# Causal multi-head attention and top-two mixture-of-experts with a shared expert

A Trainium2 kernel in raw Bass, and a series of changes to it. Each change is traced through the code, then its result is given.

The kernel projects eight sequence blocks to queries, keys and values, runs causal attention with a softmax that takes its row maxima from a first pass, and routes each token to two of eight experts beside a shared expert. The PE issues all matmuls into eight PSUM banks; ACT and DVE empty and reduce them, Pool masks the exponentials in SBUF, and SP moves rows by DMA. Block 0's first pass is unrolled ahead of the loop: `max_unit` fills a bank, `reduce_unit` takes its maxima, and `score_unit` and `exp_unit` follow. `proj_bank`, bank 7, carries the projections, the value transposes and the expert counts in turn. Counting semaphores order the engines, and each engine issues its own stream in program order.

## The inputs

The reference program's inputs, by name, type and shape:

~~~text
L0_attn_x: float32 [8, 512, 128]
L0_attn_W1: float32 [128, 384]
L0_attn_b1: float32 [384]
L0_attn_Wp: float32 [128, 128]
L0_attn_bp: float32 [128]
L0_ffn_gate_w: float32 [8, 128]
L0_ffn_expert_gate: float32 [8, 352, 128]
L0_ffn_expert_up: float32 [8, 352, 128]
L0_ffn_expert_down: float32 [8, 128, 352]
L0_ffn_shared_gate: float32 [352, 128]
L0_ffn_shared_up: float32 [352, 128]
L0_ffn_shared_down: float32 [128, 352]
~~~

## The kernel

This version passes the check below. Parts that the changes do not touch are left out, as marked.

~~~python
from contextlib import ExitStack
import concourse.bass as bass
from concourse import mybir
F32 = mybir.dt.float32
F32R = mybir.dt.float32r
BF16 = mybir.dt.bfloat16
I32 = mybir.dt.int32
U32 = mybir.dt.uint32
ALU = mybir.AluOpType
ACT = mybir.ActivationFunctionType
AX = mybir.AxisListType
P = 128
E = 128
B, S = 8, 512
T = B * S
H = 16
D = E // H
NB = S // P
NT = T // P
HG = 4
NG = H // HG
NX = 8
F = 352
FC = 3
FR = F - 2 * P
NTILE = 2 * T // P + NX
SLOTS = NTILE * P
NPAIR = NTILE // 2
PR = 2 * P
SCALE = float(D) ** -0.5
EPS = 1e-5
NEG = -1.0e30
NU = 11
ST_KB = [0, 0, 0, 0, 1, 1, 1, 1, 2, 2, 3]
ST_HEADS = [[0], [1], [2], [3], [0], [1], [2], [3], [0, 1], [2, 3], [0, 1, 2, 3]]
MX_QB = [0, 1, 1, 2, 2, 2, 2, 3, 3, 3, 3]
MX_HEADS = [[0, 1, 2, 3], [0, 1], [2, 3], [0], [1], [2], [3], [0], [1], [2], [3]]
UB = NG * NU
AHEAD = NU + 6
AV_UNITS = [4, 8, 10, 11]
PRIME_AO, PRIME_T, PRIME_F, PRIME_ATOUT = 2, 2, 1, 1
def attention_moe_kernel(nc, x, w_qkv, b_qkv, w_out, b_out, gate_w, e_gu, e_down, s_gu, s_down, out):
    x_tok = x.rearrange("b s e -> (b s) e")
    out_tok = out.rearrange("b s e -> (b s) e")
    q_rows = nc.dram_tensor("q_rows", [H, 3 * D, S], F32, kind="Internal").ap()
    k_rows = nc.dram_tensor("k_rows", [H, 3 * D, S], F32, kind="Internal").ap()
    sorted_x = nc.dram_tensor("sorted_x", [SLOTS, E], F32, kind="Internal").ap()
    sorted_y = nc.dram_tensor("sorted_y", [SLOTS, E], F32, kind="Internal").ap()
    att_T = nc.dram_tensor("att_T", [B, E, S], F32, kind="Internal").ap()
    with ExitStack() as ctx:
        def sb(name, shape, dt=F32, stack=ctx):
            return stack.enter_context(nc.sbuf_tensor(name, shape, dt))
        def ps(name, shape, stack=ctx):
            return stack.enter_context(nc.psum_tensor(name, shape, F32))
        def sem(name):
            return ctx.enter_context(nc.semaphore(name))
# ... lines 57 to 122 left out
        first.close()
        probs = sb("probs", [P, NU, S], F32, attn)
        attn.close()
        ffn = ExitStack()
# ... lines 127 to 135 left out
        s_sig = sb("s_sig", [P, FC, S], F32, ffn)
        s_hid = [sb(f"s_hid{i}", [P, FC, S], F32, ffn) for i in range(2)]
        a_in = [sb(f"a_in{i}", [P, S], F32, ffn) for i in range(2)]
        x_in = [sb(f"x_in{i}", [P, NB, E], F32, ffn) for i in range(2)]
        resT = sb("resT", [P, S], F32, ffn)
        picked = [sb(f"picked{i}", [P, 2, NB, E], F32, ffn) for i in range(2)]
        o_sb = [sb(f"o_sb{i}", [P, NB, E], F32, ffn) for i in range(2)]
        ffn.close()
        bank = [ps(f"bank{i}", [P, S]) for i in range(8)]
        st_bank, mx_bank, av_bank = bank[0:2], bank[2:4], bank[4:6]
        row_bank, proj_bank = bank[6], bank[7]
        x_ld = [sem(f"x_ld{i}") for i in range(4)]
        w_early, w_late, egu_ld = sem("w_early"), sem("w_late"), sem("egu_ld")
        consts, cleared, ones_set = sem("consts"), sem("cleared"), sem("ones_set")
        fill_done = sem("fill_done")
        stats, std_done = sem("stats"), sem("std_done")
        vec_p, stat1, o_half = sem("vec_p"), sem("stat1"), sem("o_half")
        xn_done, xT_done, xnT_done = sem("xn_done"), sem("xT_done"), sem("xnT_done")
        lg_done, lg_kept = sem("lg_done"), sem("lg_kept")
        vec = sem("vec")
        z_ready, e_ready, hot_ready, count_done, counts_kept, base_ready, routed = (
            sem(n) for n in ("z_ready", "e_ready", "hot_ready", "count_done", "counts_kept", "base_ready", "routed"))
        scattered, columns_set, vec_r = sem("scattered"), sem("columns_set"), sem("vec_r")
        qk_proj, qk_hi, qk_split = sem("qk_proj"), sem("qk_hi"), sem("qk_split")
        q_wr, k_wr = sem("q_wr"), sem("k_wr")
        qk_ld = [sem(f"qk_ld{i}") for i in range(2)]
        v_proj, v_biased, v_tr, v_ready = sem("v_proj"), sem("v_biased"), sem("v_tr"), sem("v_ready")
        mx_done, red_done, m_tr, m_ready = sem("mx_done"), sem("red_done"), sem("m_tr"), sem("m_ready")
        m_ld = [sem(f"m_ld{g}") for g in range(NG)]
        st_done, exp_done, masked, av_done, av_out, t_done = (sem(n) for n in ("st_done", "exp_done", "masked", "av_done", "av_out", "t_done"))
        inv_done, a_done, f_done, aT_ready, aT_st = (sem(n) for n in ("inv_done", "a_done", "f_done", "aT_ready", "aT_st"))
        xg_ld = [sem(f"xg_ld{i}") for i in range(2)]
        y_st = [sem(f"y_st{i}") for i in range(2)]
        xg_tr, xgT_done, gu_done, sg_done, hid_done, hid_tr, hidT_done, y_done, y_out = (
            sem(n) for n in ("xg_tr", "xgT_done", "gu_done", "sg_done", "hid_done", "hid_tr", "hidT_done", "y_done", "y_out"))
        sgu_done, ssig_done, shid_done, res_done, res_out, o_tr, o_base, o_sum = (
            sem(n) for n in ("sgu_done", "ssig_done", "shid_done", "res_done", "res_out", "o_tr", "o_base", "o_sum"))
        s_ld = [sem(f"s_ld{i}") for i in range(2)]
        got = [sem(f"got{i}") for i in range(2)]
        o_st = [sem(f"o_st{i}") for i in range(2)]
        block = ctx.enter_context(nc.Block())
        def half(b, par, n):
            if isinstance(b, int):
                return (b + n) // 2
            return b[1] + (par + n) // 2
        def at(b, par):
            return b if isinstance(b, int) else 2 * b[1] + par
        def shift(t, par, d):
            if isinstance(t, int):
                return t + d, (t + d) % 2
            return ("r", t[1] + (par + d) // 2), (par + d) % 2
        def loads_of(t):
            return t.rearrange("(g j) r t -> j r g t", j=HG)
        @block.sync
        def _(sp):
            for i in range(4):
                n = T // 4
                sp.dma_start(x_all[:, i * NT // 4:(i + 1) * NT // 4, :],
                             x_tok[i * n:(i + 1) * n, :].rearrange("(n p) e -> p n e", p=P)).then_inc(x_ld[i], 16)
                if i == 0:
                    sp.dma_start(gate[:], gate_w).then_inc(w_early, 16)
                    sp.dma_start(wqkv[:], w_qkv).then_inc(w_early, 16)
                    sp.dma_start(bqkv[:], b_qkv).then_inc(w_early, 16)
            def constant_rows(par):
                for g in range(NG):
                    sp.dma_start(k_st[par][P - 1:P, g, :].bitcast(F32), one_row[:]).then_inc(w_late, 16)
            sp.wait_ge(ones_set, 1)
            sp.wait_ge(cleared, 1)
            constant_rows(0)
            def split_rows_out(b, par):
                n = at(b, par)
                for c, (hi, lo, rows, done) in enumerate(((q_hi, q_lo, q_rows, q_wr), (k_hi, k_lo, k_rows, k_wr))):
                    sp.wait_ge(qk_split, sp.snap(2 * n + c + 1))
                    order = (hi, hi, lo) if c == 0 else (hi, lo, hi)
                    for r in range(3):
                        sp.dma_start(rows[:, r * D:(r + 1) * D, :], order[r][:].bitcast(F32)).then_inc(done, 16)
            def split_rows_in(b, par):
                n = at(b, par)
                sp.wait_ge(q_wr, sp.snap(48 * (n + 1)))
                sp.wait_ge(k_wr, sp.snap(48 * (n + 1)))
                for j in range(HG):
                    strip = slice(32 * j, 32 * j + 3 * D)
                    sp.dma_start(q_bd[par][strip, j:H:HG, :].bitcast(F32), loads_of(q_rows)[j]).then_inc(qk_ld[par], 16)
                    sp.dma_start(k_st[par][strip, :, :].bitcast(F32), loads_of(k_rows)[j]).then_inc(qk_ld[par], 16)
            def max_row_in(b, par, g):
                n = at(b, par)
                sp.wait_ge(m_ready, sp.snap(NG * n + g + 1))
                sp.dma_start(q_bd[par][P - 1:P, HG * g:HG * (g + 1), :].bitcast(F32), m_row[g][:].bitcast(F32)).then_inc(m_ld[g], 16)
            split_rows_out(0, 0)
            sp.wait_ge(cleared, 2)
            split_rows_in(0, 0)
            half_rows = SLOTS // P // 2 * E
            sp.wait_ge(cleared, 3)
            for i in range(2):
                sp.dma_start(sorted_x.rearrange("(p k) e -> p (k e)", p=P)[:, i * half_rows:(i + 1) * half_rows],
                             q_bd[1][:, 0:half_rows // S, :].bitcast(F32).rearrange("p h s -> p (h s)")).then_inc(fill_done, 16)
            sp.wait_ge(qk_ld[0], 16 * 2 * HG)
            max_row_in(0, 0, 0)
            split_rows_out(1, 1)
            sp.wait_ge(fill_done, 32)
            split_rows_in(1, 1)
            for g in range(1, NG - 1):
                max_row_in(0, 0, g)
            constant_rows(1)
            sp.dma_start(wout[:], w_out).then_inc(w_late, 16)
            sp.dma_start(bout[:], b_out).then_inc(w_late, 16)
            sp.dma_start(sgu[:], s_gu).then_inc(w_late, 16)
            sp.dma_start(sdn[:, 0:2, :], s_down[0:2 * P, :].rearrange("(c f) e -> f c e", f=P)).then_inc(w_late, 16)
            sp.dma_start(sdn[0:FR, 2, :], s_down[2 * P:F, :]).then_inc(w_late, 16)
            def attention(b, par, more, more2):
                n = at(b, par)
                nxt, _ = shift(b, par, 1)
                nxt2, _ = shift(b, par, 2)
                max_row_in(b, par, NG - 1)
                if more:
                    max_row_in(nxt, 1 - par, 0)
                if more2:
                    sp.wait_ge(qk_ld[1 - par], sp.snap(16 * 2 * HG * (half(b, par, 1) + 1)))
                    split_rows_out(nxt2, par)
                if more:
                    max_row_in(nxt, 1 - par, 1)
                if more2:
                    sp.wait_ge(st_done, sp.snap(UB * (n + 1)))
                    split_rows_in(nxt2, par)
                if more:
                    max_row_in(nxt, 1 - par, 2)
                dst = sp.snap(n * E) if not isinstance(n, int) else n * E
                sp.wait_ge(aT_ready, sp.snap(n + 1 + PRIME_ATOUT))
                sp.dma_start(att_T.rearrange("b e s -> (b e) s")[bass.ds(dst, E), :], a_T[:]).then_inc(aT_st, 16)
            with sp.Fori(0, B // 2 - 1) as i:
                for par in range(2):
                    attention(("r", i), par, True, True)
            attention(B - 2, 0, True, False)
            sp.wait_ge(st_done, UB * (B - 1))
            sp.dma_start(egu[:], e_gu).then_inc(egu_ld, 16)
            for c in range(2):
                sp.dma_start(edn[:, :, c, :], e_down[:, c * P:(c + 1) * P, :].rearrange("x f e -> f x e")).then_inc(egu_ld, 16)
            sp.dma_start(edn[0:FR, :, 2, :], e_down[:, 2 * P:F, :].rearrange("x f e -> f x e")).then_inc(egu_ld, 16)
            attention(B - 1, 1, False, False)
            sp.wait_ge(scattered, 16 * 2 * NT)
            sp.wait_ge(f_done, B + PRIME_F)
            sp.wait_ge(aT_st, 16 * (B + 1))
            def pair_rows(t, n):
                start = sp.snap(n * PR) if not isinstance(n, int) else n * PR
                return t[bass.ds(start, PR), :].rearrange("(k p) e -> p k e", p=P)
# ... lines 281 to 297 left out
            def last_in(b, par):
                n = at(b, par)
                src = n * E if isinstance(n, int) else sp.snap(n * E)
                tok = n * S if isinstance(n, int) else sp.snap(n * S)
                sp.dma_start(a_in[par][:], att_T.rearrange("b e s -> (b e) s")[bass.ds(src, E), :]).then_inc(s_ld[par], 16)
                sp.dma_start(x_in[par][:], x_tok[bass.ds(tok, S), :].rearrange("(n p) e -> p n e", p=P)).then_inc(s_ld[par], 16)
            def last_out(b, par):
                n = at(b, par)
                tok = n * S if isinstance(n, int) else sp.snap(n * S)
                sp.wait_ge(o_sum, sp.snap(n + 1))
                sp.dma_start(out_tok[bass.ds(tok, S), :].rearrange("(n p) e -> p n e", p=P), o_sb[par][:]).then_inc(o_st[par], 16)
# ... lines 309 to 320 left out
        def _(pool):
# ... lines 322 to 336 left out
            pool.memset(ones_f[:], 1.0)
            pool.memset(ones_bf[:], 1.0).then_inc(vec_p, 1)
            pool.wait_ge(vec_p, 2)
            pool.affine_select(out=mask_qk[:], in_=mask_qk[:], compare_op=ALU.is_ge, fill=NEG, base=0,
# ... lines 341 to 351 left out
            def link(ins):
                chain[0] += 1
                ins.then_inc(vec_r, 1)
                pool.wait_ge(vec_r, chain[0])
            def over_experts(out, t, op):
                link(pool.tensor_tensor(four[:], t[:, :, 0:4], t[:, :, 4:8], op))
                link(pool.tensor_tensor(two[:], four[:, :, 0:2], four[:, :, 2:4], op))
                link(pool.tensor_tensor(out, two[:, :, 0], two[:, :, 1], op))
            def mask_block(n, g, kb):
                pool.wait_ge(exp_done, n * UB + g * NU + AV_UNITS[kb])
                first = ([0] + AV_UNITS)[kb]
                heads = len(ST_HEADS[first])
# ... lines 364 to 375 left out
            def scatter(n):
                for c in range(2):
                    pool.indirect_dma_start(sorted_x, bass.IndirectOffsetOnAxis(ap=slot_idx[:, c, n:n + 1], axis=0),
                                            xn_rows[:, n, :], None).then_inc(scattered, 16)
# ... lines 380 to 402 left out
        def _(pe):
            def project(n, c, done):
                pe.matmul(proj_bank[:], wqkv[:, c, :], xnT[:, bass.ds(n * S, S)], start=True, stop=True).then_inc(done, 1)
            def v_transposes(n):
                pe.wait_ge(v_biased, n + 1)
                for k in range(NB):
                    ins = pe.transpose(proj_bank[:, k * P:(k + 1) * P], vT[:, k * P:(k + 1) * P], ident[:])
                ins.then_inc(v_tr, 1)
            def max_unit(n, par, u):
                g, k = divmod(u, NU)
                qb, heads = MX_QB[k], MX_HEADS[k]
                w = (qb + 1) * P
                dst = mx_bank[u % 2]
                if isinstance(n, int) and n == 0:
                    dst = first_mx_bank[u % 3]
                    if u >= 3:
                        pe.wait_ge(red_done, u - 2)
                else:
                    pe.wait_ge(red_done, n * UB + u - 1)
                for i, j in enumerate(heads):
                    pe.matmul(dst[:, i * w:(i + 1) * w], q_bd[par][0:P - 1, HG * g + j, qb * P:(qb + 1) * P],
                              k_st[par][0:P - 1, g, 0:w], start=(i == 0), stop=False, skip_group_check=True)
                nh = len(heads)
                diag = dst[:, 0:nh * w].rearrange("p (h w) -> p h w", h=nh)[:, :, qb * P:w]
                pe.matmul(diag, ident_bf[:], mask_qk[:, 0:nh, :], start=False, stop=True, skip_group_check=True).then_inc(mx_done, 1)
            def max_transposes(n, g):
                pe.wait_ge(red_done, n * UB + NU * (g + 1))
                pe.transpose(row_bank[0:HG * NB, 0:P], neg_max[:, g].rearrange("p h n -> p (h n)"), ident[:]).then_inc(m_tr, 1)
            def score_unit(n, par, g, u):
                kb, heads = ST_KB[u], ST_HEADS[u]
                w = S - kb * P
                dst = st_bank[(g * NU + u) % 2]
                nh = len(heads)
                if not (isinstance(n, int) and n * UB + g * NU + u < 2):
                    pe.wait_ge(exp_done, n * UB + g * NU + u - 1)
                h0 = HG * g + heads[0]
                pe.matmul(dst[:, 0:nh * w], k_st[par][:, g, kb * P:(kb + 1) * P], q_bd[par][:, h0:h0 + nh, kb * P:S],
                          start=True, stop=True).then_inc(st_done, 1)
            def value_bundle(n, par, g, kb):
                pe.wait_ge(masked, (n * NG + g) * NB + kb + 1)
                dst = av_bank[g % 2]
                if kb == 0:
                    pe.wait_ge(av_out, n * NG + g - 1 + PRIME_AO)
                for j in range(HG):
                    u, lo = [(j, 0), (4 + j, 0), (8 + j // 2, j % 2 * 2 * P), (10, j * P)][kb]
                    w = S - kb * P
                    ins = pe.matmul(dst[32 * j:32 * j + 32, kb * P:S], v32[par][:, kb, HG * g + j, :], probs[:, u, lo:lo + w],
                                    start=(kb == 0), stop=(kb == NB - 1), skip_group_check=True)
                ins.then_inc(av_done, 1)
# ... lines 452 to 460 left out
            def to_features(n):
                pe.wait_ge(a_done, (n + 1) * NG)
                for k in range(NB):
                    ins = pe.transpose(row_bank[:, k * P:(k + 1) * P], a_tok[:, k, :], ident[:])
                ins.then_inc(f_done, 1)
            def x_transposes(b):
                pe.wait_ge(xn_done, b + 1)
                if b >= 2:
                    pe.wait_ge(xnT_done, b - 1)
                for n in range(NB):
                    ins = pe.transpose(bank[b % 2][:, n * P:(n + 1) * P], xn_rows[:, b * NB + n, :], ident[:])
                ins.then_inc(xT_done, 1)
            def router(b):
                pe.wait_ge(xnT_done, b + 1)
                for n in range(b * NB, (b + 1) * NB):
                    ins = pe.matmul(lg_bank[:, n * NX:(n + 1) * NX], xnT[:, n * P:(n + 1) * P], gate[:],
                                    start=(n == 0), stop=True, skip_group_check=True)
                ins.then_inc(lg_done, 1)
            def first_project(n, c):
                if n or c:
                    pe.wait_ge(qk_split, 2 * n + c)
                pe.wait_ge(xnT_done, n + 1)
                project(n, c, v_proj if c == 2 else qk_proj)
# ... lines 484 to 487 left out
            x_transposes(0)
            first_project(0, 0)
            x_transposes(1)
            x_transposes(2)
            first_project(0, 1)
            x_transposes(3)
            for b in range(3):
                router(b)
            for b in range(4, 6):
                x_transposes(b)
                router(b - 1)
            x_transposes(6)
            x_transposes(7)
            for b in range(5, 8):
                router(b)
            def token_counts():
                pe.wait_ge(hot_ready, 1)
                pe.wait_ge(v_ready, 1)
                all_blocks = proj_bank[:, 0:(NT + 1) * NX].rearrange("p (n x) -> p n x", x=NX)
                pe.matmul(all_blocks, before[:], hot_bf[:], start=True, stop=False, skip_group_check=True)
                for m in range(NT):
                    ins = pe.matmul(all_blocks[:, m + 1:, :], ones_bf[:], hot_bf[:, m:m + 1, :].broadcast_to([P, NT - m, NX]),
                                    start=False, stop=(m == NT - 1), skip_group_check=True)
                ins.then_inc(count_done, 1)
            pe.wait_ge(consts, 3)
            pe.wait_ge(qk_ld[0], 16 * 2 * HG)
            pe.wait_ge(w_late, 16 * NG)
            pe.wait_ge(lg_kept, 1)
            for u in range(NU):
                max_unit(0, 0, u)
            first_project(1, 0)
            max_transposes(0, 0)
            for u in range(NU, AHEAD):
                max_unit(0, 0, u)
            first_project(1, 1)
            pe.wait_ge(m_ld[0], 16)
            for u in range(NU):
                score_unit(0, 0, 0, u)
                for v in range(AHEAD + 3 * u, min(AHEAD + 3 * u + 3, UB)):
                    max_unit(0, 0, v)
                if u == 3:
                    pe.wait_ge(m_ready, 1)
                    max_transposes(0, 1)
                if u == 3:
                    pe.wait_ge(qk_split, 4)
                    project(0, 2, v_proj)
                if u == 5:
                    v_transposes(0)
                if u == 7:
                    pe.wait_ge(m_ready, 2)
                    max_transposes(0, 2)
                if u == 8:
                    pe.wait_ge(v_ready, 1)
                    value_bundle(0, 0, 0, 0)
                    token_counts()
            pe.wait_ge(m_ready, 3)
            pe.wait_ge(counts_kept, 1)
            def attention(b, par, more, more2):
                n = at(b, par)
                for k in range(NG):
                    g = (k + 1) % NG
                    sn, spar = (n, par) if g else (n + 1, 1 - par)
                    for u in range(NU):
                        if g or more:
                            if u == 0:
                                pe.wait_ge(m_ld[g], 16 * (sn + 1))
                                if g == 0:
                                    pe.wait_ge(v_ready, sn + 1)
                            score_unit(sn, spar, g, u)
                        if more:
                            if k == 0 and u == 0:
                                pe.wait_ge(qk_ld[1 - par], 16 * 2 * HG * (half(b, par, 1) + 1))
                            max_unit(n + 1, 1 - par, k * NU + u)
                        if u == 0:
                            value_bundle(n, par, k, 1)
                        if u == 1:
                            value_bundle(n, par, k, 2)
                        if u == 2:
                            value_bundle(n, par, k, 3)
                        if u == 3 and k == 0:
                            pe.wait_ge(aT_ready, n + PRIME_ATOUT)
                            max_transposes(n, NG - 1)
                        if u == 3 and k and more:
                            pe.wait_ge(a_done, n * NG + k)
                            max_transposes(n + 1, k - 1)
                        if u == 5:
                            to_tokens(n, k, more)
                        if u == 6 and (g or more):
                            value_bundle(sn, spar, g, 0)
                        if u == 8 and k == NG - 1:
                            to_features(n)
                        s = k * NU + u
                        if more and s == 4:
                            pe.wait_ge(qk_split, 2 * (n + 2))
                            project(n + 1, 2, v_proj)
                        if more and s == 8:
                            v_transposes(n + 1)
                        if more2 and s == 13:
                            pe.wait_ge(v_ready, n + 2)
                            project(n + 2, 0, qk_proj)
                        if more2 and s == 18:
                            pe.wait_ge(qk_split, 2 * (n + 2) + 1)
                            project(n + 2, 1, qk_proj)
            with pe.Fori(0, B // 2 - 1) as i:
                for par in range(2):
                    attention(("r", i), par, True, True)
            attention(B - 2, 0, True, False)
            attention(B - 1, 1, False, False)
            g_bank, u_bank = bank[0:2], bank[2:4]
            xgT_bank, hidT_bank, y_bank = bank[4], bank[5:7], bank[7]
            pe.wait_ge(aT_ready, B + PRIME_ATOUT)
            pe.wait_ge(exp_done, B * UB)
            pe.wait_ge(columns_set, 2)
            pe.wait_ge(egu_ld, 16 * 4)
            pe.wait_ge(w_late, 16 * (2 * NG + 5))
            def load_columns(step):
                clamped = "DVE clamps the expert before it multiplies"
                _, cols = nc.values_load_multi_w_load_instructions(
                    columns[0:1, bass.ds(step, 1), :].rearrange("o s c -> o (s c)"), engines=[mybir.EngineType.PE], min_val=0,
                    max_val=(NX - 1) * 2 * F, skip_runtime_bounds_check_because=clamped)
                return [c if k < 2 else nc.s_assert_within(c, 0, (NX - 1) * FC * E, skip_runtime_bounds_check_because=clamped)
                        for k, c in enumerate(cols)]
            def x_step(t, par):
                n = at(t, par)
                pe.wait_ge(xg_ld[par], 16 * (half(t, par, 0) + 1))
                for k in range(2):
                    ins = pe.transpose(xgT_bank[:, k * P:(k + 1) * P], xg[par][:, k, :], ident[:])
                ins.then_inc(xg_tr, 1)
            def gate_up(t, par, cols):
                pe.wait_ge(xgT_done, at(t, par) + 1)
                w = egu[:].rearrange("p x a f -> p (x a f)")
                for k in range(2):
                    pe.matmul(g_bank[k][:, 0:F], xgT[par][:, k, :], w[:, bass.ds(cols[k], F)], start=True, stop=True)
                    pe.matmul(u_bank[k][:, 0:F], xgT[par][:, k, :], w[:, bass.ds(cols[k] + F, F)], start=True, stop=True).then_inc(gu_done, 1)
            def down(t, par, cols):
# ... lines 623 to 627 left out
                for k in range(2):
                    for c in range(FC):
                        m = min(P, F - c * P)
                        ins = pe.matmul(y_bank[:, k * E:(k + 1) * E], hidT[par][0:m, c, k, :], w[0:m, bass.ds(cols[2 + k] + c * E, E)],
                                        start=(c == 0), stop=(c == FC - 1))
                ins.then_inc(y_done, 1)
            def hid_transposes(t, par):
                pe.wait_ge(hid_done, 2 * at(t, par) + 2)
                for k in range(2):
                    for c in range(FC):
                        m = min(P, F - c * P)
                        col = (c % 2 * 2 + k) * P
                        ins = pe.transpose(hidT_bank[c // 2][0:m, col:col + P], hid[:, k, c * P:c * P + m], ident[:])
# ... lines 641 to 703 left out
        def _(act):
            def split_high(n, c):
                dst, wr = ((q_hi, q_wr), (k_hi, k_wr))[c]
                act.wait_ge(qk_proj, 2 * n + c + 1)
                if not (isinstance(n, int) and n == 0):
                    act.wait_ge(wr, 48 * n)
                act.activation(dst[:], proj_bank[:], ACT.Identity, bias=bqkv[:, c:c + 1]).then_inc(qk_hi, 1)
            def first_std(i):
                act.wait_ge(stats, i + 1)
                q = slice(i * NT // 4, (i + 1) * NT // 4)
                act.activation(std[:, q], var[:, q], ACT.Sqrt).then_inc(std_done, 1)
            def xT_out(b):
                act.wait_ge(xT_done, b + 1)
                act.activation(xnT[:, b * S:(b + 1) * S], bank[b % 2][:], ACT.Copy).then_inc(xnT_done, 1)
            act.wait_ge(w_early, 48)
            first_std(0)
# ... lines 720 to 723 left out
            first_std(2)
            xT_out(2)
            xT_out(3)
            split_high(0, 1)
            xT_out(4)
            first_std(3)
            for b in range(5, 8):
                xT_out(b)
            act.wait_ge(lg_done, B)
            act.activation(lg[:].rearrange("p n x -> p (n x)"), bank[5][:, 0:NT * NX], ACT.Copy).then_inc(lg_kept, 1)
            act.wait_ge(z_ready, 1)
            act.activation(prob[:], logit[:], ACT.Exp).then_inc(e_ready, 1)
            split_high(1, 0)
            split_high(1, 1)
            def exp_unit(n, g, u):
                w = (S - ST_KB[u] * P) * len(ST_HEADS[u])
                act.wait_ge(st_done, n * UB + g * NU + u + 1)
                if u in (0, 4, 8, 10) and not (isinstance(n, int) and n + g == 0):
                    k = (0, 4, 8, 10).index(u)
                    act.wait_ge(av_done, (n * NG + g - 1) * NB + k + 1)
                act.activation(probs[:, u, 0:w], st_bank[(g * NU + u) % 2][:, 0:w], ACT.Exp, scale=SCALE).then_inc(exp_done, 1)
            def values_out(n, g):
                act.wait_ge(av_done, (n * NG + g + 1) * NB)
                act.wait_ge(t_done, n * NG + g - 1 + PRIME_T)
                act.activation(av_sb[g % 2][:], av_bank[g % 2][:], ACT.Copy).then_inc(av_out, 1)
            def attention(b, par, more, more2):
                n = at(b, par)
                for k in range(NG):
                    g = (k + 1) % NG
                    for u in range(NU):
                        if g or more:
                            exp_unit(n if g else n + 1, g, u)
                        if u == 3:
                            values_out(n, k)
                        s = k * NU + u
                        if more2 and s == 13:
                            split_high(n + 2, 0)
                        if more2 and s == 18:
                            split_high(n + 2, 1)
            for u in range(NU):
                exp_unit(0, 0, u)
                if u == 9:
                    act.wait_ge(count_done, 1)
                    act.activation(rank[:].rearrange("p n x -> p (n x)"), proj_bank[:, 0:(NT + 1) * NX], ACT.Copy).then_inc(counts_kept, 1)
            with act.Fori(0, B // 2 - 1) as i:
                for par in range(2):
                    attention(("r", i), par, True, True)
            attention(B - 2, 0, True, False)
            attention(B - 1, 1, False, False)
            g_bank, xgT_bank, y_bank = bank[0:2], bank[4], bank[7]
            def x_out(t, par):
                n = at(t, par)
                act.wait_ge(xg_tr, n + 1)
                if not (isinstance(n, int) and n < 2):
                    act.wait_ge(gu_done, 2 * n - 2)
                act.activation(xgT[par][:].rearrange("p k m -> p (k m)"), xgT_bank[:, 0:PR], ACT.Copy).then_inc(xgT_done, 1)
            def sigmoid_part(t, par):
                n = at(t, par)
                for k in range(2):
                    act.wait_ge(gu_done, 2 * n + k + 1)
                    if not (isinstance(n, int) and n < 1):
                        act.wait_ge(hid_done, 2 * n + k - 1)
                    act.activation(sg[:, k, :], g_bank[k][:, 0:F], ACT.Silu).then_inc(sg_done, 1)
            def result(t, par):
                n = at(t, par)
                act.wait_ge(y_done, n + 1)
                if not (isinstance(n, int) and n < 2):
                    act.wait_ge(y_st[par], 16 * half(t, par, 0))
                act.activation(y_sb[par][:].rearrange("p k e -> p (k e)"), y_bank[:, 0:2 * E], ACT.Copy).then_inc(y_out, 1)
            def expert_step(t, par, has_t, has_next, has_1):
                if has_t:
# ... lines 795 to 817 left out
            def result_out(t, par):
                n = at(t, par)
                act.wait_ge(res_done, n + 1)
                if not (isinstance(n, int) and n == 0):
                    act.wait_ge(o_tr, n)
                act.activation(resT[:], bank[6][:], ACT.Identity, bias=bout[:, 0:1]).then_inc(res_out, 1)
# ... lines 824 to 832 left out
        def _(dve):
            chain = [0]
            def link(ins):
                chain[0] += 1
                ins.then_inc(vec, 1)
                dve.wait_ge(vec, chain[0])
            dve.memset(one_row[:], 1.0).then_inc(ones_set, 1)
            link(dve.memset(columns[:], 0))
            for i, (s_, n_) in enumerate(((av_out, PRIME_AO), (t_done, PRIME_T), (f_done, PRIME_F), (aT_ready, PRIME_ATOUT), (aT_st, 16))):
                dve.memset(primed[:, i:i + 1], 0.0).then_inc(s_, n_)
            QT = NT // 4
            def block_stats(i):
                dve.wait_ge(x_ld[i], 16)
                for n in range(i * QT, (i + 1) * QT):
                    ins = dve.bn_stats(bn[:, n, :], x_all[:, n, :])
                ins.then_inc(stat1, 1)
# ... lines 849 to 855 left out
            def normal_rows(i):
# ... lines 857 to 862 left out
                for n in range(i * QT, (i + 1) * QT):
                    ins = dve.tensor_scalar(xn_rows[:, n, :], x_all[:, n, :], mv[:, n, 0:1], rstd[:, n:n + 1], ALU.subtract, ALU.mult)
                    if n % NB == NB - 1:
                        ins.then_inc(xn_done, 1)
            def split_low(n, c):
                hi, lo, wr = ((q_hi, q_lo, q_wr), (k_hi, k_lo, k_wr))[c]
                dve.wait_ge(qk_hi, 2 * n + c + 1)
                if not (isinstance(n, int) and n == 0):
                    dve.wait_ge(wr, 48 * n)
                dve.scalar_tensor_tensor(out=lo[:], in0=proj_bank[:], scalar=bqkv[:, c:c + 1], in1=hi[:].bitcast(F32),
                                         op0=ALU.add, op1=ALU.subtract).then_inc(qk_split, 1)
            def value_bias(n):
                dve.wait_ge(v_proj, n + 1)
                if not (isinstance(n, int) and n == 0):
                    dve.wait_ge(v_tr, n)
                dve.tensor_scalar(vT[:], proj_bank[:], bqkv[:, 2:3], None, ALU.add).then_inc(v_biased, 1)
            def value_rows(n, par):
                dve.wait_ge(v_tr, n + 1)
                if not (isinstance(n, int) and n < 2):
                    dve.wait_ge(av_done, (n - 1) * NG * NB)
                dve.tensor_copy(v32[par][:].rearrange("p n h c -> p (n h) c")[:, :, 0:D],
                                proj_bank[:].rearrange("p (n d) -> p n d", d=D)).then_inc(v_ready, 1)
            dve.wait_ge(w_early, 48)
            block_stats(0)
# ... lines 887 to 901 left out
            link(dve.tensor_reduce(pick[:], lg[:], AX.X, ALU.max))
            dve.tensor_tensor(logit[:], lg[:], pick[:, :, None].broadcast_to(each), ALU.subtract).then_inc(z_ready, 1)
            dve.wait_ge(consts, 3)
            dve.wait_ge(e_ready, 1)
# ... lines 906 to 908 left out
            for c in range(2):
# ... lines 910 to 915 left out
                if c == 0:
                    link(dve.scalar_tensor_tensor(out=prob[:], in0=hot[0][:], scalar=-4.0, in1=prob[:], op0=ALU.mult, op1=ALU.add))
            dve.tensor_tensor(hot_bf[:, 0:NT, :], hot[0][:], hot[1][:], ALU.add).then_inc(hot_ready, 1)
            link(dve.scalar_tensor_tensor(out=pick[:], in0=best[0][:], scalar=1e-20, in1=best[1][:], op0=ALU.add, op1=ALU.add))
            link(dve.reciprocal(pick[:], pick[:]))
            for c in range(2):
                link(dve.tensor_tensor(topw[:, c, :], best[c][:], pick[:], ALU.mult))
            def reduce_unit(n, u):
                g, k = divmod(u, NU)
                qb, heads = MX_QB[k], MX_HEADS[k]
                w, nh = (qb + 1) * P, len(heads)
                src = [bank[2], bank[3], bank[5]][u % 3] if isinstance(n, int) and n == 0 else mx_bank[u % 2]
                dve.wait_ge(mx_done, n * UB + u + 1)
                dve.tensor_reduce(neg_max[:, g, heads[0]:heads[0] + nh, qb],
                                  src[:, 0:nh * w].rearrange("p (h w) -> p h w", h=nh), AX.X, ALU.max,
                                  negate=True).then_inc(red_done, 1)
            def max_rows(n, g):
                dve.wait_ge(m_tr, n * NG + g + 1)
                if not (isinstance(n, int) and n == 0):
                    dve.wait_ge(m_ld[g], 16 * n)
                dve.tensor_copy(m_row[g][:], row_bank[0:HG * NB, 0:P]).then_inc(m_ready, 1)
            def normalise(n, g):
                dve.wait_ge(t_done, n * NG + g + 1 + PRIME_T)
                o = row_bank[:].rearrange("p (n c) -> p n c", c=32)
                dve.reciprocal(inv_sum[:], o[:, :, D]).then_inc(inv_done, 1)
                dve.wait_ge(inv_done, n * NG + g + 1)
                if g == 0:
                    dve.wait_ge(f_done, n + PRIME_F)
                dve.tensor_tensor(a_tok[:, :, g * HG * D:(g + 1) * HG * D].rearrange("p n (h d) -> p n h d", d=D),
                                  row_bank[:].rearrange("p (n h c) -> p n h c", h=HG, c=32)[:, :, :, 0:D],
                                  inv_sum[:].rearrange("p (n h) -> p n h", h=HG)[:, :, :, None].broadcast_to([P, NB, HG, D]),
                                  ALU.mult).then_inc(a_done, 1)
            for u in range(UB):
                reduce_unit(0, u)
                if u == NU - 1:
                    split_low(1, 0)
                    max_rows(0, 0)
                if u == AHEAD - 1:
                    split_low(1, 1)
                if u == AHEAD + 12:
                    max_rows(0, 1)
                    value_bias(0)
                if u == AHEAD + 18:
                    value_rows(0, 0)
            max_rows(0, 2)
            dve.wait_ge(counts_kept, 1)
            link(dve.tensor_scalar(rows_i[:], rank[:, NT, :], float(P - 1), None, ALU.add))
            link(dve.tensor_scalar(rows_i[:], rows_i[:], -P, None, ALU.bitwise_and))
            link(dve.tensor_copy(rows_f[:], rows_i[:]))
            link(dve.tensor_tensor_scan(end_row[:], ones_f[:], rows_f[:], 0.0, ALU.mult, ALU.add))
            dve.tensor_tensor(base_row[:], end_row[:], rows_f[:], ALU.subtract).then_inc(base_ready, 1)
            tiles = [1, NTILE, NX]
            link(dve.tensor_tensor(past[:], end_row[0:1, None, :].broadcast_to(tiles), tile_start[:, :, None].broadcast_to(tiles), ALU.is_le))
            link(dve.tensor_reduce(tile_f[:], past[:], AX.X, ALU.add))
            pairs = tile_f[:].rearrange("o (p k) -> o p k", k=2)
            dve.tensor_scalar(columns[:, 0:NPAIR, 0:2], pairs, float(NX - 1), float(2 * F), ALU.min, ALU.mult).then_inc(columns_set, 1)
            dve.tensor_scalar(columns[:, 2:NPAIR + 2, 2:4], pairs, float(NX - 1), float(FC * E), ALU.min, ALU.mult).then_inc(columns_set, 1)
            def attention(b, par, more, more2):
                n = at(b, par)
                for k in range(NG):
                    for u in range(NU):
                        s = k * NU + u
                        if more:
                            reduce_unit(n + 1, s)
                        if u == 3 and k == 0:
                            max_rows(n, NG - 1)
                        if u == 3 and k and more:
                            max_rows(n + 1, k - 1)
                        if u == 6:
                            normalise(n, k)
                        if more and s == 4:
                            value_bias(n + 1)
                        if more and s == 8:
                            value_rows(n + 1, 1 - par)
                        if more2 and s == 13:
                            split_low(n + 2, 0)
                        if more2 and s == 18:
                            split_low(n + 2, 1)
                        if u == 9 and k == NG - 1:
                            dve.wait_ge(f_done, n + 1 + PRIME_F)
                            dve.wait_ge(aT_st, 16 * (n + 1))
                            dve.tensor_copy(a_T[:], row_bank[:]).then_inc(aT_ready, 1)
# ... lines 998 to 1061 left out
_OUTS = [((B, S, E), "float32")]
def kernel(L0_attn_x, L0_attn_W1, L0_attn_b1, L0_attn_Wp, L0_attn_bp, L0_ffn_gate_w, L0_ffn_expert_gate,
# ... lines 1064 to 1079 left out
    for name, a in laid_out.items():
        a = np.ascontiguousarray(a)
        arrays[f"in_{name}"] = a
        args[name] = nc.dram_tensor(f"in_{name}", a.shape, mybir.dt.from_np(a.dtype), kind="ExternalInput").ap()
    (shape, dtype), = _OUTS
    out = nc.dram_tensor("out_0", shape, mybir.dt.from_np(np.dtype(dtype)), kind="ExternalOutput").ap()
# ... lines 1086 to 1089 left out
~~~

## The check

Each version is built for the chip and then run in the instruction-level simulator with its race detector on. The run must end, and the outputs must be finite and agree with the reference within bounds. A version can fail by a data race (a PSUM bank conflict among them), a semaphore race, a deadlock, NaN or inf, wrong values, a read of memory that it has not written, or a refusal by the build. The simulator fills memory that was never written with NaN and refuses most reads of bytes that still belong to an earlier tile.

## Change 1, to the kernel above

This one passes the check and is taken as given; later changes start from it.

~~~diff
--- before.py
+++ after.py
@@ -145,6 +145,7 @@
         st_bank, mx_bank, av_bank = bank[0:2], bank[2:4], bank[4:6]
         row_bank, proj_bank = bank[6], bank[7]
         x_ld = [sem(f"x_ld{i}") for i in range(4)]
+        ones_ld = [sem(f"ones_ld{i}") for i in range(2)]
         w_early, w_late, egu_ld = sem("w_early"), sem("w_late"), sem("egu_ld")
         consts, cleared, ones_set = sem("consts"), sem("cleared"), sem("ones_set")
         fill_done = sem("fill_done")
@@ -198,7 +199,7 @@
                     sp.dma_start(bqkv[:], b_qkv).then_inc(w_early, 16)
             def constant_rows(par):
                 for g in range(NG):
-                    sp.dma_start(k_st[par][P - 1:P, g, :].bitcast(F32), one_row[:]).then_inc(w_late, 16)
+                    sp.dma_start(k_st[par][P - 1:P, g, :].bitcast(F32), one_row[:]).then_inc(ones_ld[par], 16)
             sp.wait_ge(ones_set, 1)
             sp.wait_ge(cleared, 1)
             constant_rows(0)
@@ -234,9 +235,9 @@
             split_rows_out(1, 1)
             sp.wait_ge(fill_done, 32)
             split_rows_in(1, 1)
+            constant_rows(1)
             for g in range(1, NG - 1):
                 max_row_in(0, 0, g)
-            constant_rows(1)
             sp.dma_start(wout[:], w_out).then_inc(w_late, 16)
             sp.dma_start(bout[:], b_out).then_inc(w_late, 16)
             sp.dma_start(sgu[:], s_gu).then_inc(w_late, 16)
@@ -502,7 +503,7 @@
                 router(b)
             def token_counts():
                 pe.wait_ge(hot_ready, 1)
-                pe.wait_ge(v_ready, 1)
+                pe.wait_ge(qk_split, 2)
                 all_blocks = proj_bank[:, 0:(NT + 1) * NX].rearrange("p (n x) -> p n x", x=NX)
                 pe.matmul(all_blocks, before[:], hot_bf[:], start=True, stop=False, skip_group_check=True)
                 for m in range(NT):
@@ -511,12 +512,14 @@
                 ins.then_inc(count_done, 1)
             pe.wait_ge(consts, 3)
             pe.wait_ge(qk_ld[0], 16 * 2 * HG)
-            pe.wait_ge(w_late, 16 * NG)
+            pe.wait_ge(ones_ld[0], 16 * NG)
             pe.wait_ge(lg_kept, 1)
             for u in range(NU):
                 max_unit(0, 0, u)
+            max_transposes(0, 0)
+            token_counts()
+            pe.wait_ge(counts_kept, 1)
             first_project(1, 0)
-            max_transposes(0, 0)
             for u in range(NU, AHEAD):
                 max_unit(0, 0, u)
             first_project(1, 1)
@@ -599,7 +602,7 @@
             pe.wait_ge(exp_done, B * UB)
             pe.wait_ge(columns_set, 2)
             pe.wait_ge(egu_ld, 16 * 4)
-            pe.wait_ge(w_late, 16 * (2 * NG + 5))
+            pe.wait_ge(w_late, 16 * 5)
             def load_columns(step):
                 clamped = "DVE clamps the expert before it multiplies"
                 _, cols = nc.values_load_multi_w_load_instructions(
@@ -733,6 +736,8 @@
             act.activation(lg[:].rearrange("p n x -> p (n x)"), bank[5][:, 0:NT * NX], ACT.Copy).then_inc(lg_kept, 1)
             act.wait_ge(z_ready, 1)
             act.activation(prob[:], logit[:], ACT.Exp).then_inc(e_ready, 1)
+            act.wait_ge(count_done, 1)
+            act.activation(rank[:].rearrange("p n x -> p (n x)"), proj_bank[:, 0:(NT + 1) * NX], ACT.Copy).then_inc(counts_kept, 1)
             split_high(1, 0)
             split_high(1, 1)
             def exp_unit(n, g, u):
@@ -762,9 +767,6 @@
                             split_high(n + 2, 1)
             for u in range(NU):
                 exp_unit(0, 0, u)
-                if u == 9:
-                    act.wait_ge(count_done, 1)
-                    act.activation(rank[:].rearrange("p n x -> p (n x)"), proj_bank[:, 0:(NT + 1) * NX], ACT.Copy).then_inc(counts_kept, 1)
             with act.Fori(0, B // 2 - 1) as i:
                 for par in range(2):
                     attention(("r", i), par, True, True)
@@ -948,8 +950,9 @@
             for u in range(UB):
                 reduce_unit(0, u)
                 if u == NU - 1:
+                    max_rows(0, 0)
+                if u == NU + 2:
                     split_low(1, 0)
-                    max_rows(0, 0)
                 if u == AHEAD - 1:
                     split_low(1, 1)
                 if u == AHEAD + 12:
~~~

## Change 2, on top of change 1

~~~diff
--- before.py
+++ after.py
@@ -145,7 +145,6 @@
         st_bank, mx_bank, av_bank = bank[0:2], bank[2:4], bank[4:6]
         row_bank, proj_bank = bank[6], bank[7]
         x_ld = [sem(f"x_ld{i}") for i in range(4)]
-        ones_ld = [sem(f"ones_ld{i}") for i in range(2)]
         w_early, w_late, egu_ld = sem("w_early"), sem("w_late"), sem("egu_ld")
         consts, cleared, ones_set = sem("consts"), sem("cleared"), sem("ones_set")
         fill_done = sem("fill_done")
@@ -199,7 +198,7 @@
                     sp.dma_start(bqkv[:], b_qkv).then_inc(w_early, 16)
             def constant_rows(par):
                 for g in range(NG):
-                    sp.dma_start(k_st[par][P - 1:P, g, :].bitcast(F32), one_row[:]).then_inc(ones_ld[par], 16)
+                    sp.dma_start(k_st[par][P - 1:P, g, :].bitcast(F32), one_row[:]).then_inc(w_late, 16)
             sp.wait_ge(ones_set, 1)
             sp.wait_ge(cleared, 1)
             constant_rows(0)
@@ -512,7 +511,7 @@
                 ins.then_inc(count_done, 1)
             pe.wait_ge(consts, 3)
             pe.wait_ge(qk_ld[0], 16 * 2 * HG)
-            pe.wait_ge(ones_ld[0], 16 * NG)
+            pe.wait_ge(w_late, 16 * NG)
             pe.wait_ge(lg_kept, 1)
             for u in range(NU):
                 max_unit(0, 0, u)
@@ -542,9 +541,8 @@
                 if u == 8:
                     pe.wait_ge(v_ready, 1)
                     value_bundle(0, 0, 0, 0)
-                    token_counts()
             pe.wait_ge(m_ready, 3)
-            pe.wait_ge(counts_kept, 1)
+            pe.wait_ge(w_late, 16 * 2 * NG)
             def attention(b, par, more, more2):
                 n = at(b, par)
                 for k in range(NG):
@@ -602,7 +600,7 @@
             pe.wait_ge(exp_done, B * UB)
             pe.wait_ge(columns_set, 2)
             pe.wait_ge(egu_ld, 16 * 4)
-            pe.wait_ge(w_late, 16 * 5)
+            pe.wait_ge(w_late, 16 * (2 * NG + 5))
             def load_columns(step):
                 clamped = "DVE clamps the expert before it multiplies"
                 _, cols = nc.values_load_multi_w_load_instructions(
~~~

The constant rows count on `w_late` again instead of `ones_ld`, the later `token_counts()` call is removed, and the PE waits for `w_late` at `16 * 2 * NG` before attention. Two things are to be checked: whether that `w_late` value can be reached only once all `constant_rows(1)` transfers have landed, and whether `proj_bank` stays correctly ordered without the removed `counts_kept` wait.

`constant_rows(0)` adds 4 × 16 = 64 to `w_late` and `constant_rows(1)` another 64, to 128. SP then issues `max_row_in(0, 0, 1)` and `max_row_in(0, 0, 2)` and five weight loads, `wout` first, each adding 16 to the same semaphore. SP reaches `wout` once `m_ready` is 3, a value the PE has also seen when it comes to `pe.wait_ge(w_late, 16 * 2 * NG)`. No wait separates the `wout` load from that line.

The Trainium skill's page "DMA: Bandwidth & Descriptors" states that completion is not FIFO per issuing engine. Then 64, three rows of `constant_rows(1)` and `wout` also make 128. The wait can pass with one row of ones missing, and `score_unit` for block 1 reads that row in partition 127 of `k_st[1]`. The increment by `wout` races with the wait, on a chip as well.

`proj_bank` is in order. The single `token_counts()` is followed by `pe.wait_ge(counts_kept, 1)` ahead of `first_project(1, 0)`, and `value_rows(0, 0)` has read the bank before `v_ready` 1. The fault is the shared `w_late`.

Verdict: it fails with a semaphore race.

Result: the version failed with a semaphore race.

~~~text
SemaphoreRace: SP (I-117) increments semaphore 105:w_late from 128 to 144 and is not ordered after PE (I-1602)'s wait for it >= 128, which can be met by SP (I-109) (incremented it to 80), SP (I-110) (incremented it to 96), SP (I-111) (incremented it to 112), SP (I-112) (incremented it to 128) and also by SP (I-110) (incremented it to 96), SP (I-111) (incremented it to 112), SP (I-112) (incremented it to 128) and this update: on hardware the wait may pass after either.
~~~

## Change 3, on top of change 1

~~~diff
--- before.py
+++ after.py
@@ -501,15 +501,16 @@
             x_transposes(7)
             for b in range(5, 8):
                 router(b)
-            def token_counts():
+            all_counts = proj_bank[:, 0:(NT + 1) * NX].rearrange("p (n x) -> p n x", x=NX)
+            def count_in_block():
                 pe.wait_ge(hot_ready, 1)
                 pe.wait_ge(qk_split, 2)
-                all_blocks = proj_bank[:, 0:(NT + 1) * NX].rearrange("p (n x) -> p n x", x=NX)
-                pe.matmul(all_blocks, before[:], hot_bf[:], start=True, stop=False, skip_group_check=True)
-                for m in range(NT):
-                    ins = pe.matmul(all_blocks[:, m + 1:, :], ones_bf[:], hot_bf[:, m:m + 1, :].broadcast_to([P, NT - m, NX]),
-                                    start=False, stop=(m == NT - 1), skip_group_check=True)
-                ins.then_inc(count_done, 1)
+                pe.matmul(all_counts, before[:], hot_bf[:], start=True, stop=False, skip_group_check=True)
+            def count_to_later_blocks(m):
+                ins = pe.matmul(all_counts[:, m + 1:, :], ones_bf[:], hot_bf[:, m:m + 1, :].broadcast_to([P, NT - m, NX]),
+                                start=False, stop=(m == NT - 1), skip_group_check=True)
+                if m == NT - 1:
+                    ins.then_inc(count_done, 1)
             pe.wait_ge(consts, 3)
             pe.wait_ge(qk_ld[0], 16 * 2 * HG)
             pe.wait_ge(ones_ld[0], 16 * NG)
@@ -517,12 +518,13 @@
             for u in range(NU):
                 max_unit(0, 0, u)
             max_transposes(0, 0)
-            token_counts()
+            count_in_block()
+            for u in range(NU, AHEAD):
+                max_unit(0, 0, u)
+                for m in range(6 * (u - NU), min(6 * (u - NU) + 6, NT)):
+                    count_to_later_blocks(m)
             pe.wait_ge(counts_kept, 1)
             first_project(1, 0)
-            for u in range(NU, AHEAD):
-                max_unit(0, 0, u)
-            first_project(1, 1)
             pe.wait_ge(m_ld[0], 16)
             for u in range(NU):
                 score_unit(0, 0, 0, u)
@@ -531,6 +533,8 @@
                 if u == 3:
                     pe.wait_ge(m_ready, 1)
                     max_transposes(0, 1)
+                if u == 0:
+                    first_project(1, 1)
                 if u == 3:
                     pe.wait_ge(qk_split, 4)
                     project(0, 2, v_proj)
@@ -542,9 +546,8 @@
                 if u == 8:
                     pe.wait_ge(v_ready, 1)
                     value_bundle(0, 0, 0, 0)
-                    token_counts()
             pe.wait_ge(m_ready, 3)
-            pe.wait_ge(counts_kept, 1)
+            pe.wait_ge(ones_ld[1], 16 * NG)
             def attention(b, par, more, more2):
                 n = at(b, par)
                 for k in range(NG):
@@ -951,9 +954,9 @@
                 reduce_unit(0, u)
                 if u == NU - 1:
                     max_rows(0, 0)
-                if u == NU + 2:
+                if u == AHEAD - 1:
                     split_low(1, 0)
-                if u == AHEAD - 1:
+                if u == AHEAD + 2:
                     split_low(1, 1)
                 if u == AHEAD + 12:
                     max_rows(0, 1)
~~~

The count matmuls are spread between `max_unit` calls, both `first_project(1, ...)` calls and their `split_low` steps move later, and an `ones_ld[1]` wait replaces the second count. Two things are to be checked: whether the count group in `proj_bank` accumulates all `NT` blocks undisturbed before `rank` is copied, and whether the new order of PE, ACT and DVE waits lets every engine advance.

`count_in_block()` waits for `qk_split` 2, so block 0's query and key projections have been read, and its `start=True` matmul opens a group on 264 columns of bank 7. For u = 11 to 16 the inner range gives five times six blocks and then m = 30 and 31: all 32. The `max_unit` matmuls between them fill banks 2, 3 and 5, where `reduce_unit` reads; the Trainium skill's page "PSUM — Partial Sum Buffer" confines a start's clearing to its own bank. `count_done` rides on m = 31, and `first_project(1, 0)` stands behind `counts_kept`, so `rank` receives the whole sum.

DVE reduces units 0 to 16 before `split_low(1, 0)`, so `red_done` reaches 17; `max_unit` 16 needs 14 and units 17 to 19 need at most 17. ACT copies, then `split_high(1, 0)` finds `qk_proj` 3 and `qk_split` becomes 3, which admits `first_project(1, 1)` at `u == 0`. `split_low(1, 1)` follows `reduce_unit(0, 19)`; units 20 to 22 need at most 20. With `qk_split` 4, SP issues `constant_rows(1)`, whose 4 × 16 meets `ones_ld[1]` at 64.

Verdict: it passes the check.

Result: the version passed the check.

## Change 4, on top of change 1

~~~diff
--- before.py
+++ after.py
@@ -235,9 +235,9 @@
             split_rows_out(1, 1)
             sp.wait_ge(fill_done, 32)
             split_rows_in(1, 1)
-            constant_rows(1)
             for g in range(1, NG - 1):
                 max_row_in(0, 0, g)
+            constant_rows(1)
             sp.dma_start(wout[:], w_out).then_inc(w_late, 16)
             sp.dma_start(bout[:], b_out).then_inc(w_late, 16)
             sp.dma_start(sgu[:], s_gu).then_inc(w_late, 16)
@@ -542,9 +542,8 @@
                 if u == 8:
                     pe.wait_ge(v_ready, 1)
                     value_bundle(0, 0, 0, 0)
-                    token_counts()
             pe.wait_ge(m_ready, 3)
-            pe.wait_ge(counts_kept, 1)
+            pe.wait_ge(ones_ld[1], 16 * NG)
             def attention(b, par, more, more2):
                 n = at(b, par)
                 for k in range(NG):
~~~

`constant_rows(1)` is issued after the `max_row_in` loop, the second `token_counts()` call is dropped, and the PE waits on `ones_ld[1]` instead of `counts_kept` before attention. Two things are to be checked: whether SP can issue `constant_rows(1)` without needing work the PE does after its `ones_ld[1]` wait, and whether the earlier `counts_kept` wait suffices to protect `proj_bank` until `rank` is copied.

SP comes to `constant_rows(1)` after `max_row_in(0, 0, 2)`, which waits for `m_ready` 3. DVE raises `m_ready` to 2 in `max_rows(0, 1)` and to 3 in `max_rows(0, 2)`; these need `max_transposes(0, 1)` and `max_transposes(0, 2)`, issued by the PE at `u == 3` and `u == 7` of the score loop. The loop's last `max_unit`, 43, is issued at `u == 8`, so DVE can finish its 44 reductions. `qk_split` 4, which `split_rows_out(1, 1)` wants, follows from `first_project(1, 1)`, earlier still. Everything SP needs precedes the PE's new wait, and that wait is met exactly by 4 × 16 = 64 on `ones_ld[1]`.

The one remaining `token_counts()` waits for `qk_split` 2 and puts `count_done` on its last matmul. ACT waits for that, copies 264 columns into `rank` and raises `counts_kept` to 1; the PE waits for 1 before `first_project(1, 0)` writes `proj_bank` again. Later writers wait for `qk_split` 3, `qk_split` 4 and `v_biased` 1, and the `v_ready` wait at `u == 8` covers the read in `value_rows(0, 0)`. DVE reads `rank` after `counts_kept` 1.

Verdict: it passes the check.

Result: the version passed the check.
